# A change to a kernel

A Trainium2 kernel in Tile. Each change is traced through the code before it is run; then its result is given, and at the end why.

## The inputs

From the reference program:

~~~python
kernel_name = 'mk_gnn_preln_d1_gnn_r8_3109e3'
_drawn_inputs = setup_inputs
def setup_inputs(seed: int=0):
    np.random.seed(seed)
    _w = jnp.asarray
    def _rec_inputs():
        import jax
        import jax.numpy as jnp
        _gk = jax.random.key(seed)
        x = -0.0003713 + 1 * jax.random.normal(jax.random.fold_in(_gk, 1), (6250, 256), jnp.float32)
        _s = jax.random.randint(jax.random.fold_in(_gk, 2), (100000,), 0, 6250, jnp.int32)
        _d = jax.random.randint(jax.random.fold_in(_gk, 3), (100000,), 0, 6250, jnp.int32)
        _loop = jnp.arange(6250, dtype=jnp.int32)
        src = jnp.concatenate([_s, _d, _loop])
        dst = jnp.concatenate([_d, _s, _loop])
        _o = jnp.argsort(dst, stable=True)
        src = src[_o]
        dst = dst[_o]
        edge_attr_65 = 0.000166551 + 1.00014 * jax.random.normal(jax.random.fold_in(_gk, 11), (206250, 65), jnp.float32)
        return (x, src, dst, edge_attr_65)
    x, src, dst, edge_attr_65 = _rec_inputs()
    def _L0_gnn_setup():
        import jax, jax.numpy as jnp
        import numpy as np
        N_NODES = 6250
        N_EDGES = 100000
        D = 256
        F_EDGE = 64
        LN_EPS = 1e-05
        key = jax.random.key(seed)
        ks = jax.random.split(key, 12)
        s = 0.05
        return {'x': jax.random.normal(ks[0], (N_NODES, D), jnp.float32), 'edge_index': jax.random.randint(ks[1], (2, N_EDGES), 0, N_NODES, jnp.int64), 'edge_attr': jax.random.normal(ks[2], (N_EDGES, F_EDGE + 1), jnp.float32), 'W_e1': jax.random.normal(ks[3], (D, F_EDGE), jnp.float32) * s, 'b_e1': jnp.zeros((D,), jnp.float32), 'W_e2': jax.random.normal(ks[4], (D, D), jnp.float32) * s, 'b_e2': jnp.zeros((D,), jnp.float32), 'W_le': jax.random.normal(ks[5], (D, D), jnp.float32) * s, 'b_le': jnp.zeros((D,), jnp.float32), 'W_g1': jax.random.normal(ks[6], (D, D), jnp.float32) * s, 'b_g1': jnp.zeros((D,), jnp.float32), 'ln_g': jnp.ones((D,), jnp.float32), 'ln_b': jnp.zeros((D,), jnp.float32), 'W_g2': jax.random.normal(ks[7], (D, D), jnp.float32) * s, 'b_g2': jnp.zeros((D,), jnp.float32)}
    _L0_gnn_all = _L0_gnn_setup()
    _L0_gnn_in = {k: v for k, v in _L0_gnn_all.items() if k in ('W_e1', 'b_e1', 'W_e2', 'b_e2', 'W_le', 'b_le', 'W_g1', 'b_g1', 'ln_g', 'ln_b', 'W_g2', 'b_g2')}
    del _L0_gnn_all
    return {'x': x, 'src': src, 'dst': dst, 'edge_attr_65': edge_attr_65, 'L0_gnn_W_e1': _L0_gnn_in['W_e1'], 'L0_gnn_b_e1': _L0_gnn_in['b_e1'], 'L0_gnn_W_e2': _L0_gnn_in['W_e2'], 'L0_gnn_b_e2': _L0_gnn_in['b_e2'], 'L0_gnn_W_le': _L0_gnn_in['W_le'], 'L0_gnn_b_le': _L0_gnn_in['b_le'], 'L0_gnn_W_g1': _L0_gnn_in['W_g1'], 'L0_gnn_b_g1': _L0_gnn_in['b_g1'], 'L0_gnn_ln_g': _L0_gnn_in['ln_g'], 'L0_gnn_ln_b': _L0_gnn_in['ln_b'], 'L0_gnn_W_g2': _L0_gnn_in['W_g2'], 'L0_gnn_b_g2': _L0_gnn_in['b_g2']}
def setup_inputs(seed=0):
    import zlib
    import numpy as np
    out = dict(_drawn_inputs(seed))
    spreads = {'L0_gnn_b_e1': (0.0, 2.0),
     'L0_gnn_b_e2': (0.0, 0.445),
     'L0_gnn_b_le': (0.0, 0.1),
     'L0_gnn_b_g1': (0.0, 2.0),
     'L0_gnn_ln_g': (1.0, 0.2),
     'L0_gnn_ln_b': (0.0, 0.1),
     'L0_gnn_b_g2': (0.0, 0.1)}
    factors = {'edge_attr_65': 4.079, 'L0_gnn_W_e1': 4.893}
    for name, (base, spread) in spreads.items():
        noise = np.random.default_rng([zlib.crc32(name.encode()), seed]).standard_normal(out[name].shape)
        drawn = base * np.exp(spread * noise) if base else spread * noise
        out[name] = jnp.asarray(drawn.astype(out[name].dtype))
    for name, factor in factors.items():
        out[name] = (out[name] * factor).astype(out[name].dtype)
    return out
~~~

## The kernel

This version passes the check below.

~~~python
from collections import deque
from contextlib import ExitStack
import concourse.bass as bass
import concourse.tile as tile
from concourse import mybir
from concourse.masks import make_identity, make_lower_triangular
from concourse._compat import with_exitstack
F32 = mybir.dt.float32
I32 = mybir.dt.int32
AF = mybir.ActivationFunctionType
ALU = mybir.AluOpType
AX = mybir.AxisListType
PSUM = bass.MemoryType.PSUM
DRAM = bass.MemoryType.DRAM
P = 128
N = 6250
D = 256
F = 64
E = 206250
EPS = 1e-5
NW = -(-N // P)
S = 4
L = 6
W = 32
GE = S * L * P
NF = E // GE
NB = NF * L + 1
NT = NB * S
NG = NF + 1
NP = -(-NB // 2)
MARGIN = 1024
DEG = E // N
AHEAD = 8
CH = 4
assert DEG * N == E and NF * GE + S * P >= E
def group_of(b):
    return b // L
def blocks_of(g):
    return range(g * L, min((g + 1) * L, NB))
def windows_of(g):
    lo = (GE * g - MARGIN) // DEG
    hi = (GE * (g + 1) + MARGIN) // DEG
    return [w for w in range(NW) if w * P <= hi and (w + 1) * P > lo]
def groups_of(w):
    return [g for g in range(NG) if w in windows_of(g)]
def chunks():
    t = 0
    while t < NW:
        n = min(CH, N // P - t)
        if n <= 0:
            yield t, N - t * P, 1
            return
        yield t, P, n
        t += n
def rows(ap, t, p, n):
    return ap[t * P:t * P + p * n, :].rearrange("(t p) d -> p t d", p=p)
@with_exitstack
def gnn_kernel(ctx: ExitStack, tc: tile.TileContext, x, src_c, dst_c, dst_r, pol_c, raw_t, w_e1t, b_e1c,
               w_e2, b_e2c, w_let, b_le, w_g1t, b_g1, ln_gc, ln_bc, w_g2t, b_g2, out):
    nc = tc.nc
    const = ctx.enter_context(tc.tile_pool(name="const", bufs=1))
    dram = ctx.enter_context(tc.tile_pool(name="dram", bufs=1, space=DRAM))
    hb_d = dram.tile([N, D], F32, name="hb_d")
    def load(name, shape, src, eng):
        t = const.tile(shape, src.dtype, name=name)
        eng.dma_start(out=t, in_=src)
        return t
    def brow(name, v, eng):
        return load(name, [P, D], v.rearrange("(o d) -> o d", o=1).to_broadcast([P, D]), eng)
    def vec(w_t):
        return w_t.rearrange("(c p) n -> p c n", p=P)
    ident = const.tile([P, P], F32, name="ident")
    eps_t = const.tile([P, 1], F32, name="eps_t")
    we1_s = const.tile([P, D], F32, name="we1_s")
    wc_s = const.tile([P, 2, D], F32, name="wc_s")
    bc_s = const.tile([P, 2, D], F32, name="bc_s")
    h_s = const.tile([P, NW, D], F32, name="h_s")
    src_s = const.tile([P, NT], I32, name="src_s")
    pol_s = const.tile([P, NT], F32, name="pol_s")
    rel = const.tile([P, NT], F32, name="rel")
    base_b = const.tile([P, NG, S], F32, name="base_b")
    rowid = const.tile([P, NG], F32, name="rowid")
    iota_w = const.tile([P, W], F32, name="iota_w")
    iota_p = const.tile([P, P], F32, name="iota_p")
    ones = const.tile([P, P], F32, name="ones")
    bad_i = const.tile([1, 1], I32, name="bad_i")
    def node_stats(pool, p, t, row_of):
        mv = pool.tile([P, t, 2], F32, name=f"mv{t}")
        for i in range(t):
            st = pool.tile([P, 6], F32, name="st")
            nc.vector.bn_stats(st[:p], row_of(i))
            nc.vector.bn_aggr(mv[:p, i, :], st[:p])
        rs = pool.tile([P, t], F32, name=f"rs{t}")
        nc.scalar.activation(rs[:p], mv[:p, :, 1], AF.Sqrt, bias=eps_t[:p])
        nc.vector.reciprocal(rs[:p], rs[:p])
        return mv, rs
    def finish_nodes(nd, ps, w, n, aT):
        r = w * P
        def first():
            ph = ps()
            for c in range(2):
                nc.tensor.matmul(ph[:n, 0, :], aT[:, c, :n], wg1_s[:, c, :], start=c == 0, stop=c == 1)
            hs = nd.tile([P, D], F32, name="hs")
            nc.vector.tensor_add(hs[:n], ph[:n, 0, :], bg1_b[:n])
            mv, rs = node_stats(nd, n, 1, lambda i: hs[:n])
            nc.vector.tensor_scalar(hs[:n], hs[:n], mv[:n, 0, 0:1], rs[:n], op0=ALU.subtract, op1=ALU.mult)
            return hs
        def second(hs):
            pt = ps()
            for c in range(2):
                nc.tensor.transpose(pt[:, 0, c * P:c * P + n], hs[:n, c * P:(c + 1) * P], ident[:n, :n])
            nT = nd.tile([P, 2, P], F32, name="nT")
            for c in range(2):
                nc.scalar.activation(nT[:, c, :n], pt[:, 0, c * P:c * P + n], AF.Relu, bias=lnb_s[:, c:c + 1],
                                     scale=lng_s[:, c:c + 1])
            return nT
        def third(nT, xt):
            po = ps()
            for c in range(2):
                nc.tensor.matmul(po[:n, 0, :], nT[:, c, :n], wg2_s[:, c, :], start=c == 0, stop=c == 1)
            ot = nd.tile([P, D], F32, name="ot")
            nc.vector.tensor_add(ot[:n], po[:n, 0, :], bg2_b[:n])
            nc.vector.tensor_add(ot[:n], ot[:n], xt[:n])
            nc.sync.dma_start(out=out[bass.ds(r, n), :], in_=ot[:n])
        def load_x():
            xt = nd.tile([P, D], F32, name="xt3")
            nc.sync.dma_start(out=xt[:n], in_=x[bass.ds(r, n), :])
            return xt
        return first, second, third, load_x
    fast = ExitStack()
    fast.enter_context(tc.manual_schedule())
    with fast:
        nc.vector.memset(eps_t, EPS)
        nc.vector.memset(ones, 1.0)
        make_identity(nc, ident)
        nc.gpsimd.iota(iota_w, pattern=[[1, W]], base=0, channel_multiplier=0, allow_small_or_imprecise_dtypes=True)
        nc.gpsimd.iota(iota_p, pattern=[[1, P]], base=0, channel_multiplier=0, allow_small_or_imprecise_dtypes=True)
        p32 = const.tile([P, 1], F32, name="p32")
        for j in range(S):
            nc.gpsimd.iota(p32[j * W:(j + 1) * W], pattern=[[0, 1]], base=0, channel_multiplier=1,
                           allow_small_or_imprecise_dtypes=True)
        ble_b = brow("ble_b", b_le, nc.scalar)
        nc.scalar.dma_start(out=src_s, in_=src_c[:, :NT])
        be1_s = load("be1_s", [P, 2], b_e1c, nc.scalar)
        be2_s = load("be2_s", [P, 2], b_e2c, nc.scalar)
        for s in range(2):
            nc.scalar.dma_start(out=we1_s[s * F:(s + 1) * F, :], in_=w_e1t)
        with tc.tile_pool(name="p1", bufs=4) as p1:
            for t0, p, t in chunks():
                xt = p1.tile([P, CH, D], F32, name="xt")
                nc.sync.dma_start(out=xt[:p, :t], in_=rows(x, t0, p, t))
                mv, rs = node_stats(p1, p, t, lambda i: xt[:p, i, :])
                nm = p1.tile([P, CH], F32, name="nm")
                nc.vector.scalar_tensor_tensor(nm[:p, :t], mv[:p, :, 0], -1.0, rs[:p], op0=ALU.mult, op1=ALU.mult)
                for i in range(t):
                    nc.scalar.activation(h_s[:p, t0 + i, :], xt[:p, i, :], AF.Relu, bias=nm[:p, i:i + 1],
                                         scale=rs[:p, i:i + 1])
                hb = p1.tile([P, CH, D], F32, name="hb")
                for i in range(t):
                    nc.gpsimd.tensor_add(hb[:p, i, :], h_s[:p, t0 + i, :], ble_b[:p])
                nc.sync.dma_start(out=rows(hb_d, t0, p, t), in_=hb[:p, :t])
        wg1_s = load("wg1_s", [P, 2, D], vec(w_g1t), nc.scalar)
        wg2_s = load("wg2_s", [P, 2, D], vec(w_g2t), nc.scalar)
        bg1_b = brow("bg1_b", b_g1, nc.scalar)
        bg2_b = brow("bg2_b", b_g2, nc.scalar)
        lng_s = load("lng_s", [P, 2], ln_gc, nc.scalar)
        lnb_s = load("lnb_s", [P, 2], ln_bc, nc.scalar)
        with tc.tile_pool(name="w0", bufs=1) as w0, tc.tile_pool(name="ps0", bufs=2, space=PSUM) as ps0:
            we2_s = w0.tile([P, 2, D], F32, name="we2_s")
            nc.scalar.dma_start(out=we2_s, in_=vec(w_e2))
            wle_s = w0.tile([P, 2, D], F32, name="wle_s")
            nc.scalar.dma_start(out=wle_s, in_=vec(w_let))
            dst_i = w0.tile([P, NT], I32, name="dst_i")
            nc.scalar.dma_start(out=dst_i, in_=dst_c[:, :NT])
            nc.scalar.dma_start(out=pol_s, in_=pol_c[:, :NT])
            for k in range(2):
                pw = ps0.tile([P, D], F32, name="pw")
                for j in range(2):
                    nc.tensor.matmul(pw, we2_s[:, j, k * P:(k + 1) * P], wle_s[:, j, :], start=j == 0, stop=j == 1)
                nc.vector.tensor_copy(wc_s[:, k, :], pw)
            be2_b = w0.tile([P, 2, P], F32, name="be2_b")
            for j in range(2):
                nc.vector.tensor_copy(be2_b[:, j, :], be2_s[:, j:j + 1].to_broadcast([P, P]))
            pw = ps0.tile([P, D], F32, name="pw")
            for j in range(2):
                nc.tensor.matmul(pw, be2_b[:, j, :], wle_s[:, j, :], start=j == 0, stop=j == 1)
            for i in range(2):
                nc.vector.tensor_copy(bc_s[:, i, :], pw)
            nc.vector.tensor_scalar(pol_s, pol_s, 0.0, 1.0, op0=ALU.max, op1=ALU.min)
            nc.vector.tensor_scalar_add(pol_s, pol_s, 0.01)
            dst_f = w0.tile([P, NT], F32, name="dst_f")
            nc.vector.tensor_copy(dst_f, dst_i)
            pb = ps0.tile([P, NG, S], F32, name="pb")
            full = NF * L * S
            nc.tensor.matmul(pb[:, :NF, :], ones[0:1, :],
                             dst_f[0:1, :full].rearrange("o (g r) -> o g r", r=L * S)[:, :, :S], start=True, stop=True)
            nc.tensor.matmul(pb[:, NF, :], ones[0:1, :], dst_f[0:1, full:], start=True, stop=True)
            nc.vector.tensor_copy(base_b, pb)
            nc.vector.tensor_tensor(
                rel[:, :full].rearrange("p (g k j) -> p g k j", k=L, j=S),
                dst_f[:, :full].rearrange("p (g k j) -> p g k j", k=L, j=S),
                base_b[:, :NF, :].rearrange("p g (o j) -> p g o j", o=1).to_broadcast([P, NF, L, S]), ALU.subtract)
            nc.vector.tensor_tensor(rel[:, full:], dst_f[:, full:], base_b[:, NF, :], ALU.subtract)
            for j in range(S):
                q = slice(j * W, (j + 1) * W)
                nc.vector.tensor_scalar(rowid[q], base_b[q, :, j], p32[q], None, op0=ALU.add)
            ec = w0.tile([P, NT], F32, name="ec")
            nc.gpsimd.iota(ec[:, :full], pattern=[[GE, NF], [0, L * S]], base=GE // 2, channel_multiplier=0,
                           allow_small_or_imprecise_dtypes=True)
            nc.gpsimd.iota(ec[:, full:], pattern=[[0, S]], base=GE // 2 + NF * GE, channel_multiplier=0,
                           allow_small_or_imprecise_dtypes=True)
            far = w0.tile([P, 2], F32, name="far")
            off = w0.tile([P, NT], F32, name="off")
            nc.vector.scalar_tensor_tensor(ec, dst_f, float(DEG), ec, op0=ALU.mult, op1=ALU.subtract)
            nc.vector.tensor_reduce(far[:, 0:1], ec, axis=AX.X, op=ALU.max, apply_absolute_value=True)
            nc.vector.tensor_scalar_add(off, rel, -0.5 * (W - 1))
            nc.vector.tensor_reduce(far[:, 1:2], off, axis=AX.X, op=ALU.max, apply_absolute_value=True)
            bad = w0.tile([P, 2], F32, name="bad")
            nc.vector.tensor_scalar(bad[:, 0:1], far[:, 0:1], float(GE // 2 + MARGIN), None, op0=ALU.is_gt)
            nc.vector.tensor_scalar(bad[:, 1:2], far[:, 1:2], 0.5 * (W - 1), None, op0=ALU.is_gt)
            pq = ps0.tile([2, 1], F32, name="pq")
            nc.tensor.matmul(pq, bad, ones[:, 0:1], start=True, stop=True)
            bad2 = w0.tile([2, 1], F32, name="bad2")
            nc.vector.tensor_copy(bad2, pq)
            pq1 = ps0.tile([1, 1], F32, name="pq1")
            nc.tensor.matmul(pq1, bad2, ones[0:2, 0:1], start=True, stop=True)
            nc.vector.tensor_copy(bad_i, pq1)
        with tc.tile_pool(name="ld", bufs=3) as ld, tc.tile_pool(name="sel", bufs=2) as sel_p, \
                tc.tile_pool(name="e1", bufs=6) as e1_p, tc.tile_pool(name="hg", bufs=AHEAD + 2) as hg_p, \
                tc.tile_pool(name="msg", bufs=10) as msg_p, tc.tile_pool(name="ms", bufs=5) as ms_p, \
                tc.tile_pool(name="sel2", bufs=6) as sel2_p, tc.tile_pool(name="nd", bufs=2) as nd, \
                tc.tile_pool(name="pse", bufs=4, space=PSUM) as pse, \
                tc.tile_pool(name="psz", bufs=3, space=PSUM) as psz, \
                tc.tile_pool(name="psd", bufs=1, space=PSUM) as psd:
            raw, sel, e1, hg, msg, ms = {}, {}, {}, {}, {}, {}
            pds = {}
            NU = 2 * NB
            def load_pair(q):
                raw[q] = ld.tile([P, 512], F32, name="raw")
                nc.sync.dma_start(out=raw[q], in_=raw_t[q])
            def gather(u):
                if u >= NU:
                    return
                hg[u] = hg_p.tile([P, 2, D], F32, name="hg")
                for i in range(2):
                    t = 2 * u + i
                    nc.gpsimd.indirect_dma_start(
                        out=hg[u][:, i, :], out_offset=None, in_=hb_d,
                        in_offset=bass.IndirectOffsetOnAxis(ap=src_s[:, t:t + 1], axis=0))
            def select(g):
                n = len(blocks_of(g)) * S
                t = g * L * S
                sel[g] = sel_p.tile([P, L * S, W], F32, name="sel")
                nc.vector.tensor_tensor(
                    sel[g][:, :n, :], iota_w.rearrange("p (o w) -> p o w", o=1).to_broadcast([P, n, W]),
                    rel[:, t:t + n].rearrange("p (t o) -> p t o", o=1).to_broadcast([P, n, W]), ALU.is_equal)
            def first_layer(q):
                bs = [b for b in (2 * q, 2 * q + 1) if b < NB]
                for b in bs:
                    e1[b] = e1_p.tile([P, 2, 512], F32, name="e1")
                pe = {}
                for c in range(2):
                    for s, b in enumerate(bs):
                        pe[s, c] = pse.tile([P, 512], F32, name="pe")
                        nc.tensor.matmul(pe[s, c], we1_s[s * F:(s + 1) * F, c * P:(c + 1) * P],
                                         raw[q][s * F:(s + 1) * F, :], start=True, stop=True)
                for c in range(2):
                    for s, b in enumerate(bs):
                        nc.scalar.activation(e1[b][:, c, :], pe[s, c], AF.Relu, bias=be1_s[:, c:c + 1])
                raw.pop(q)
            def message(u):
                b, v = divmod(u, 2)
                pz = psz.tile([P, 2, D], F32, name="pz")
                for i in range(2):
                    k = (2 * v + i) * P
                    for c in range(2):
                        nc.tensor.matmul(pz[:, i, :], e1[b][:, c, k:k + P], wc_s[:, c, :], start=c == 0, stop=c == 1)
                nc.vector.tensor_add(pz, pz, bc_s)
                msg[u] = msg_p.tile([P, 2, D], F32, name="msg")
                for i in range(2):
                    nc.vector.scalar_tensor_tensor(msg[u][:, i, :], pz[:, i, :], pol_s[:, 2 * u + i:2 * u + i + 1],
                                                   hg[u][:, i, :], op0=ALU.mult, op1=ALU.add)
                nc.scalar.activation(msg[u], msg[u], AF.Relu)
                hg.pop(u)
                if v == 1:
                    e1.pop(b)
            def add_up(b):
                g = group_of(b)
                k = b - g * L
                if k == 0:
                    pds[g] = psd.tile([P, D], F32, name="pd")
                for j in range(S):
                    m = msg[2 * b + j // 2]
                    nc.tensor.matmul(pds[g][j * W:(j + 1) * W, :], sel[g][:, k * S + j, :], m[:, j % 2, :],
                                     start=k == 0, stop=b == blocks_of(g)[-1])
                msg.pop(2 * b)
                msg.pop(2 * b + 1)
                if b == blocks_of(g)[-1]:
                    ms[g] = ms_p.tile([P, D], F32, name="ms")
                    nc.scalar.activation(ms[g], pds.pop(g), AF.Copy)
                    sel.pop(g)
                    for w in range(NW):
                        if groups_of(w)[-1] == g:
                            node_work(w)
            chores = deque()
            def node_work(w):
                n = min(P, N - w * P)
                gs = groups_of(w)
                box = {}
                def ps():
                    return psz.tile([P, 2, D], F32, name="pz")
                def spread():
                    box["sel2"] = []
                    for g in gs:
                        s2 = sel2_p.tile([P, P], F32, name="s2")
                        nc.vector.tensor_scalar(s2, iota_p, rowid[:, g:g + 1], float(-w * P), op0=ALU.subtract,
                                                op1=ALU.is_equal)
                        box["sel2"].append(s2)
                    box["steps"] = None
                def gather_rows():
                    pa = ps()
                    for c in range(2):
                        o = pa[:, 0, c * P:c * P + n]
                        cs = slice(c * P, (c + 1) * P)
                        nc.tensor.matmul(o, h_s[:n, w, cs], ident[:n, :n], start=True, stop=False)
                        for i, g in enumerate(gs):
                            nc.tensor.matmul(o, ms[g][:, cs], box["sel2"][i][:, :n], start=False, stop=i == len(gs) - 1)
                    aT = nd.tile([P, 2, P], F32, name="aT")
                    if n == P:
                        nc.scalar.activation(aT, pa[:, 0, :].rearrange("p (c n) -> p c n", c=2), AF.Copy)
                    else:
                        for c in range(2):
                            nc.scalar.activation(aT[:, c, :n], pa[:, 0, c * P:c * P + n], AF.Copy)
                    box["steps"] = finish_nodes(nd, ps, w, n, aT)
                    box["xt"] = box["steps"][3]()
                def one():
                    box["hs"] = box["steps"][0]()
                def two():
                    box["nT"] = box["steps"][1](box["hs"])
                def three():
                    box["steps"][2](box["nT"], box["xt"])
                chores.extend([spread, gather_rows, one, two, three])
            def chore():
                if chores:
                    chores.popleft()()
            load_pair(0)
            load_pair(1)
            for u in range(AHEAD):
                gather(u)
            select(0)
            first_layer(0)
            for q in range(NP):
                bs = [b for b in (2 * q, 2 * q + 1) if b < NB]
                if q + 2 < NP:
                    load_pair(q + 2)
                if bs[0] % L == 0 and group_of(bs[0]) + 1 < NG:
                    select(group_of(bs[0]) + 1)
                us = [u for b in bs for u in (2 * b, 2 * b + 1)]
                for i, u in enumerate(us):
                    gather(u + AHEAD)
                    message(u)
                    if i == 1:
                        if q:
                            add_up(2 * q - 2)
                            add_up(2 * q - 1)
                        if q + 1 < NP:
                            first_layer(q + 1)
                    chore()
            for b in bs:
                add_up(b)
            while chores:
                chore()
    flag = nc.values_load(bad_i[0:1, 0:1], min_val=0, max_val=2 * P)
    with tc.If(flag > 0):
        any_order(tc, dram, locals())
def any_order(tc, dram, v):
    nc = tc.nc
    acc_d = dram.tile([N + P, D], F32, name="acc_d")
    h_s, hb_d, we1_s, wc_s, bc_s, be1_s, ident = (v[k] for k in ("h_s", "hb_d", "we1_s", "wc_s", "bc_s", "be1_s", "ident"))
    raw_t, src_c, dst_c, dst_r, pol_c = (v[k] for k in ("raw_t", "src_c", "dst_c", "dst_r", "pol_c"))
    T = 2 * S
    with tc.tile_pool(name="sc", bufs=1) as sc, tc.tile_pool(name="sk", bufs=2) as sk, \
            tc.tile_pool(name="sp1", bufs=1, space=PSUM) as sp1, tc.tile_pool(name="sp2", bufs=2, space=PSUM) as sp2:
        tri = sc.tile([P, P], F32, name="tri")
        make_lower_triangular(nc, tri, 1.0, diag=True)
        spare = sc.tile([P, 1], F32, name="spare")
        nc.gpsimd.iota(spare, pattern=[[0, 1]], base=N, channel_multiplier=1, allow_small_or_imprecise_dtypes=True)
        zero = sc.tile([P, D], F32, name="zero")
        nc.vector.memset(zero, 0.0)
        full = N // P
        nc.sync.dma_start(out=rows(acc_d, 0, P, full), in_=h_s[:, :full, :])
        nc.sync.dma_start(out=acc_d[full * P:N, :], in_=h_s[:N - full * P, full, :])
        nc.sync.dma_start(out=acc_d[N:N + P, :], in_=zero)
        with tc.For_i(0, NP, 1) as q:
            raw = sk.tile([P, 512], F32, name="raw_a")
            nc.sync.dma_start(out=raw, in_=raw_t[bass.ds(q, 1)].rearrange("o p n -> p (o n)"))
            src = sk.tile([P, T], I32, name="src_a")
            nc.sync.dma_start(out=src, in_=src_c[:, bass.ds(q * T, T)])
            pol = sk.tile([P, T], F32, name="pol_a")
            nc.sync.dma_start(out=pol, in_=pol_c[:, bass.ds(q * T, T)])
            nc.vector.tensor_scalar(pol, pol, 0.0, 1.0, op0=ALU.max, op1=ALU.min)
            nc.vector.tensor_scalar_add(pol, pol, 0.01)
            dst_i = sk.tile([P, T], I32, name="dst_a")
            nc.sync.dma_start(out=dst_i, in_=dst_c[:, bass.ds(q * T, T)])
            dst = sk.tile([P, T], F32, name="dstf_a")
            nc.vector.tensor_copy(dst, dst_i)
            dms = sk.tile([P, T], F32, name="dms_a")
            nc.vector.tensor_scalar(dms, dst, spare, None, op0=ALU.subtract)
            row_i = sk.tile([P, T * P], I32, name="row_a")
            nc.sync.dma_start(out=row_i, in_=dst_r[bass.ds(q, 1), :].to_broadcast([P, T * P]))
            row = sk.tile([P, T * P], F32, name="rowf_a")
            nc.vector.tensor_copy(row, row_i)
            e1 = sk.tile([P, 2, 2, 512], F32, name="e1_a")
            for s in range(2):
                for c in range(2):
                    pe = sp1.tile([P, 512], F32, name="pe_a")
                    nc.tensor.matmul(pe, we1_s[s * F:(s + 1) * F, c * P:(c + 1) * P], raw[s * F:(s + 1) * F, :],
                                     start=True, stop=True)
                    nc.scalar.activation(e1[:, s, c, :], pe, AF.Relu, bias=be1_s[:, c:c + 1])
            for t in range(T):
                s, k = divmod(t, S)
                hg = sk.tile([P, D], F32, name="hg_a")
                nc.gpsimd.indirect_dma_start(out=hg, out_offset=None, in_=hb_d,
                                             in_offset=bass.IndirectOffsetOnAxis(ap=src[:, t:t + 1], axis=0))
                same = sk.tile([P, P], F32, name="same_a")
                cnt = sk.tile([P, 1], F32, name="cnt_a")
                nc.vector.scalar_tensor_tensor(same, row[:, t * P:(t + 1) * P], dst[:, t:t + 1], tri,
                                               op0=ALU.is_equal, op1=ALU.mult, accum_out=cnt)
                to = sk.tile([P, 1], F32, name="to_a")
                nc.vector.scalar_tensor_tensor(to, cnt, 1.0, dms[:, t:t + 1], op0=ALU.is_equal, op1=ALU.mult)
                idx = sk.tile([P, 1], I32, name="idx_a")
                nc.vector.tensor_scalar(idx, to, spare, None, op0=ALU.add)
                pz = sp2.tile([P, D], F32, name="pz_a")
                for c in range(2):
                    nc.tensor.matmul(pz, e1[:, s, c, k * P:(k + 1) * P], wc_s[:, c, :], start=c == 0, stop=c == 1)
                z = sk.tile([P, D], F32, name="z_a")
                nc.vector.tensor_add(z, pz, bc_s[:, 0, :])
                nc.vector.scalar_tensor_tensor(z, z, pol[:, t:t + 1], hg, op0=ALU.mult, op1=ALU.add)
                nc.scalar.activation(z, z, AF.Relu)
                pd = sp2.tile([P, D], F32, name="pd_a")
                nc.tensor.matmul(pd, same, z, start=True, stop=True)
                m = sk.tile([P, D], F32, name="m_a")
                nc.scalar.activation(m, pd, AF.Copy)
                nc.gpsimd.indirect_dma_start(out=acc_d, out_offset=bass.IndirectOffsetOnAxis(ap=idx, axis=0),
                                             in_=m, in_offset=None, compute_op=ALU.add)
        def nodes(w, n):
            ac = sk.tile([P, D], F32, name="ac_a")
            nc.sync.dma_start(out=ac[:n], in_=acc_d[bass.ds(w * P, n), :])
            aT = sk.tile([P, 2, P], F32, name="aT_a")
            for c in range(2):
                pt = sp1.tile([P, P], F32, name="pt_a")
                nc.tensor.transpose(pt[:, :n], ac[:n, c * P:(c + 1) * P], ident[:n, :n])
                nc.scalar.activation(aT[:, c, :n], pt[:, :n], AF.Copy)
            one, two, three, load_x = v["finish_nodes"](sk, lambda: sp1.tile([P, 1, D], F32, name="ps_a"), w, n, aT)
            three(two(one()), load_x())
        with tc.For_i(0, full, 1) as w:
            nodes(w, P)
        nodes(full, N - full * P)
def kernel(x, src, dst, edge_attr_65, L0_gnn_W_e1, L0_gnn_b_e1, L0_gnn_W_e2, L0_gnn_b_e2, L0_gnn_W_le, L0_gnn_b_le,
           L0_gnn_W_g1, L0_gnn_b_g1, L0_gnn_ln_g, L0_gnn_ln_b, L0_gnn_W_g2, L0_gnn_b_g2):
    import numpy as np
    import concourse.bacc as bacc
    from concourse.bass_utils import run_bass_kernel_spmd
    def laid(a):
        return np.ascontiguousarray(np.asarray(a))
    def padded(a, n, fill):
        a = np.asarray(a)
        p = np.full((n,) + a.shape[1:], fill, a.dtype)
        p[:a.shape[0]] = a
        return p
    def tiles(a, fill):
        a = padded(a, NT * P, fill)
        a = a.reshape((NT, P) + a.shape[1:])
        o = np.empty_like(a)
        n = NF * L * S
        o[:n] = np.swapaxes(a[:n].reshape((NF, S, L) + a.shape[1:]), 1, 2).reshape(o[:n].shape)
        o[n:] = a[n:]
        return o
    def cols(v):
        return laid(np.asarray(v).reshape(2, P).T)
    def edge_cols(a, fill):
        return laid(padded(tiles(a, fill), NP * 2 * S, fill).T)
    attr = np.asarray(edge_attr_65)
    raw = padded(tiles(attr[:, 1:], 0), NP * 2 * S, 0).reshape(NP, 2, S * P, F)
    ins = {
        "x": laid(x),
        "src_c": edge_cols(src, 0),
        "dst_c": edge_cols(dst, N),
        "dst_r": padded(tiles(dst, N), NP * 2 * S, N).reshape(NP, 2 * S * P),
        "pol_c": edge_cols(attr[:, 0], 0),
        "raw_t": laid(raw.transpose(0, 1, 3, 2)).reshape(NP, P, S * P),
        "w_e1t": laid(np.asarray(L0_gnn_W_e1).T),
        "b_e1c": cols(L0_gnn_b_e1),
        "w_e2": laid(L0_gnn_W_e2),
        "b_e2c": cols(L0_gnn_b_e2),
        "w_let": laid(np.asarray(L0_gnn_W_le).T),
        "b_le": laid(L0_gnn_b_le),
        "w_g1t": laid(np.asarray(L0_gnn_W_g1).T),
        "b_g1": laid(L0_gnn_b_g1),
        "ln_gc": cols(L0_gnn_ln_g),
        "ln_bc": cols(L0_gnn_ln_b),
        "w_g2t": laid(np.asarray(L0_gnn_W_g2).T),
        "b_g2": laid(L0_gnn_b_g2),
    }
    nc = bacc.Bacc("TRN2", target_bir_lowering=False, num_devices=1)
    arrays = {f"in_{k}_dram": a for k, a in ins.items()}
    args = [nc.dram_tensor(k, a.shape, mybir.dt.from_np(a.dtype), kind="ExternalInput").ap()
            for k, a in arrays.items()]
    args.append(nc.dram_tensor("out_0_dram", (N, D), F32, kind="ExternalOutput").ap())
    with tile.TileContext(nc) as tc:
        gnn_kernel(tc, *args)
    r = run_bass_kernel_spmd(nc, [arrays], core_ids=[0])
    return r.results[0]["out_0_dram"]
~~~

## The check

Each version is built for the chip and then run in the instruction-level simulator with its race detector on. The run must end, and the outputs must be finite and agree with the reference within bounds. A version can fail by a data race, a semaphore race, a deadlock, NaN or inf, wrong values, a read of memory that it has not written, or a refusal by the build. The simulator fills memory that was never written with NaN and refuses most reads of bytes that still belong to an earlier tile. Tile gives a tile its slot at its first write; tiles of one tag take their slots in the order in which the code first writes them, while other ready work may be reordered; a deadlock over slots is found when the kernel is built.

## Change 1, to the kernel above

~~~diff
--- before.py
+++ after.py
@@ -105,10 +105,14 @@
             mv, rs = node_stats(nd, n, 1, lambda i: hs[:n])
             nc.vector.tensor_scalar(hs[:n], hs[:n], mv[:n, 0, 0:1], rs[:n], op0=ALU.subtract, op1=ALU.mult)
             return hs
-        def second(hs):
+        def second(hs, plain=False):
             pt = ps()
             for c in range(2):
-                nc.tensor.transpose(pt[:, 0, c * P:c * P + n], hs[:n, c * P:(c + 1) * P], ident[:n, :n])
+                if plain:
+                    nc.tensor.matmul(pt[:, 0, c * P:c * P + n], hs[:n, c * P:(c + 1) * P], ident[:n, :n],
+                                     start=True, stop=True)
+                else:
+                    nc.tensor.transpose(pt[:, 0, c * P:c * P + n], hs[:n, c * P:(c + 1) * P], ident[:n, :n])
             nT = nd.tile([P, 2, P], F32, name="nT")
             for c in range(2):
                 nc.scalar.activation(nT[:, c, :n], pt[:, 0, c * P:c * P + n], AF.Relu, bias=lnb_s[:, c:c + 1],
@@ -140,15 +144,35 @@
             nc.gpsimd.iota(p32[j * W:(j + 1) * W], pattern=[[0, 1]], base=0, channel_multiplier=1,
                            allow_small_or_imprecise_dtypes=True)
         ble_b = brow("ble_b", b_le, nc.scalar)
-        nc.scalar.dma_start(out=src_s, in_=src_c[:, :NT])
         be1_s = load("be1_s", [P, 2], b_e1c, nc.scalar)
         be2_s = load("be2_s", [P, 2], b_e2c, nc.scalar)
         for s in range(2):
             nc.scalar.dma_start(out=we1_s[s * F:(s + 1) * F, :], in_=w_e1t)
-        with tc.tile_pool(name="p1", bufs=4) as p1:
-            for t0, p, t in chunks():
-                xt = p1.tile([P, CH, D], F32, name="xt")
-                nc.sync.dma_start(out=xt[:p, :t], in_=rows(x, t0, p, t))
+        pro = ExitStack()
+        w0 = pro.enter_context(tc.tile_pool(name="w0", bufs=1))
+        ec = w0.tile([P, NT], F32, name="ec")
+        full = NF * L * S
+        nc.gpsimd.iota(ec[:, :full], pattern=[[GE, NF], [0, L * S]], base=GE // 2, channel_multiplier=0,
+                       allow_small_or_imprecise_dtypes=True)
+        nc.gpsimd.iota(ec[:, full:], pattern=[[0, S]], base=GE // 2 + NF * GE, channel_multiplier=0,
+                       allow_small_or_imprecise_dtypes=True)
+        we2_s = w0.tile([P, 2, D], F32, name="we2_s")
+        nc.scalar.dma_start(out=we2_s, in_=vec(w_e2))
+        wle_s = w0.tile([P, 2, D], F32, name="wle_s")
+        nc.scalar.dma_start(out=wle_s, in_=vec(w_let))
+        dst_i = w0.tile([P, NT], I32, name="dst_i")
+        with tc.tile_pool(name="p1", bufs=4) as p1, tc.tile_pool(name="p1x", bufs=6) as p1x:
+            parts = list(chunks())
+            xts = {}
+            def load_rows(k):
+                if k < len(parts):
+                    t0, p, t = parts[k]
+                    xts[k] = p1x.tile([P, CH, D], F32, name="xt")
+                    nc.sync.dma_start(out=xts[k][:p, :t], in_=rows(x, t0, p, t))
+            for k in range(5):
+                load_rows(k)
+            for k, (t0, p, t) in enumerate(parts):
+                xt = xts.pop(k)
                 mv, rs = node_stats(p1, p, t, lambda i: xt[:p, i, :])
                 nm = p1.tile([P, CH], F32, name="nm")
                 nc.vector.scalar_tensor_tensor(nm[:p, :t], mv[:p, :, 0], -1.0, rs[:p], op0=ALU.mult, op1=ALU.mult)
@@ -158,21 +182,19 @@
                 hb = p1.tile([P, CH, D], F32, name="hb")
                 for i in range(t):
                     nc.gpsimd.tensor_add(hb[:p, i, :], h_s[:p, t0 + i, :], ble_b[:p])
+                load_rows(k + 5)
                 nc.sync.dma_start(out=rows(hb_d, t0, p, t), in_=hb[:p, :t])
+                if k == 5:
+                    nc.scalar.dma_start(out=dst_i, in_=dst_c[:, :NT])
+                    nc.scalar.dma_start(out=pol_s, in_=pol_c[:, :NT])
+                    nc.scalar.dma_start(out=src_s, in_=src_c[:, :NT])
         wg1_s = load("wg1_s", [P, 2, D], vec(w_g1t), nc.scalar)
         wg2_s = load("wg2_s", [P, 2, D], vec(w_g2t), nc.scalar)
         bg1_b = brow("bg1_b", b_g1, nc.scalar)
         bg2_b = brow("bg2_b", b_g2, nc.scalar)
         lng_s = load("lng_s", [P, 2], ln_gc, nc.scalar)
         lnb_s = load("lnb_s", [P, 2], ln_bc, nc.scalar)
-        with tc.tile_pool(name="w0", bufs=1) as w0, tc.tile_pool(name="ps0", bufs=2, space=PSUM) as ps0:
-            we2_s = w0.tile([P, 2, D], F32, name="we2_s")
-            nc.scalar.dma_start(out=we2_s, in_=vec(w_e2))
-            wle_s = w0.tile([P, 2, D], F32, name="wle_s")
-            nc.scalar.dma_start(out=wle_s, in_=vec(w_let))
-            dst_i = w0.tile([P, NT], I32, name="dst_i")
-            nc.scalar.dma_start(out=dst_i, in_=dst_c[:, :NT])
-            nc.scalar.dma_start(out=pol_s, in_=pol_c[:, :NT])
+        with tc.tile_pool(name="ps0", bufs=2, space=PSUM) as ps0:
             for k in range(2):
                 pw = ps0.tile([P, D], F32, name="pw")
                 for j in range(2):
@@ -191,7 +213,6 @@
             dst_f = w0.tile([P, NT], F32, name="dst_f")
             nc.vector.tensor_copy(dst_f, dst_i)
             pb = ps0.tile([P, NG, S], F32, name="pb")
-            full = NF * L * S
             nc.tensor.matmul(pb[:, :NF, :], ones[0:1, :],
                              dst_f[0:1, :full].rearrange("o (g r) -> o g r", r=L * S)[:, :, :S], start=True, stop=True)
             nc.tensor.matmul(pb[:, NF, :], ones[0:1, :], dst_f[0:1, full:], start=True, stop=True)
@@ -204,11 +225,6 @@
             for j in range(S):
                 q = slice(j * W, (j + 1) * W)
                 nc.vector.tensor_scalar(rowid[q], base_b[q, :, j], p32[q], None, op0=ALU.add)
-            ec = w0.tile([P, NT], F32, name="ec")
-            nc.gpsimd.iota(ec[:, :full], pattern=[[GE, NF], [0, L * S]], base=GE // 2, channel_multiplier=0,
-                           allow_small_or_imprecise_dtypes=True)
-            nc.gpsimd.iota(ec[:, full:], pattern=[[0, S]], base=GE // 2 + NF * GE, channel_multiplier=0,
-                           allow_small_or_imprecise_dtypes=True)
             far = w0.tile([P, 2], F32, name="far")
             off = w0.tile([P, NT], F32, name="off")
             nc.vector.scalar_tensor_tensor(ec, dst_f, float(DEG), ec, op0=ALU.mult, op1=ALU.subtract)
@@ -225,6 +241,7 @@
             pq1 = ps0.tile([1, 1], F32, name="pq1")
             nc.tensor.matmul(pq1, bad2, ones[0:2, 0:1], start=True, stop=True)
             nc.vector.tensor_copy(bad_i, pq1)
+        pro.close()
         with tc.tile_pool(name="ld", bufs=3) as ld, tc.tile_pool(name="sel", bufs=2) as sel_p, \
                 tc.tile_pool(name="e1", bufs=6) as e1_p, tc.tile_pool(name="hg", bufs=AHEAD + 2) as hg_p, \
                 tc.tile_pool(name="msg", bufs=10) as msg_p, tc.tile_pool(name="ms", bufs=5) as ms_p, \
@@ -233,11 +250,14 @@
                 tc.tile_pool(name="psz", bufs=3, space=PSUM) as psz, \
                 tc.tile_pool(name="psd", bufs=1, space=PSUM) as psd:
             raw, sel, e1, hg, msg, ms = {}, {}, {}, {}, {}, {}
+            now = [0]
+            def way():
+                return sum(now[0] >= k for k in (40, 80, 120, 162))
             pds = {}
             NU = 2 * NB
-            def load_pair(q):
+            def load_pair(q, eng):
                 raw[q] = ld.tile([P, 512], F32, name="raw")
-                nc.sync.dma_start(out=raw[q], in_=raw_t[q])
+                eng.dma_start(out=raw[q], in_=raw_t[q])
             def gather(u):
                 if u >= NU:
                     return
@@ -250,6 +270,16 @@
             def select(g):
                 n = len(blocks_of(g)) * S
                 t = g * L * S
+                if g >= 54:
+                    sel[g] = sel_p.tile([P, L * S, P], F32, name="selw", bufs=2)
+                    nc.vector.memset(sel[g], 0.0)
+                    for j in range(S):
+                        nc.vector.tensor_tensor(
+                            sel[g][:, j:n:S, j * W:(j + 1) * W],
+                            iota_w.rearrange("p (o w) -> p o w", o=1).to_broadcast([P, n // S, W]),
+                            rel[:, t + j:t + n:S].rearrange("p (t o) -> p t o", o=1).to_broadcast([P, n // S, W]),
+                            ALU.is_equal)
+                    return
                 sel[g] = sel_p.tile([P, L * S, W], F32, name="sel")
                 nc.vector.tensor_tensor(
                     sel[g][:, :n, :], iota_w.rearrange("p (o w) -> p o w", o=1).to_broadcast([P, n, W]),
@@ -291,6 +321,10 @@
                     pds[g] = psd.tile([P, D], F32, name="pd")
                 for j in range(S):
                     m = msg[2 * b + j // 2]
+                    if g >= 54:
+                        nc.tensor.matmul(pds[g], sel[g][:, k * S + j, :], m[:, j % 2, :], start=k == 0 and j == 0,
+                                         stop=b == blocks_of(g)[-1] and j == S - 1)
+                        continue
                     nc.tensor.matmul(pds[g][j * W:(j + 1) * W, :], sel[g][:, k * S + j, :], m[:, j % 2, :],
                                      start=k == 0, stop=b == blocks_of(g)[-1])
                 msg.pop(2 * b)
@@ -336,23 +370,24 @@
                 def one():
                     box["hs"] = box["steps"][0]()
                 def two():
-                    box["nT"] = box["steps"][1](box["hs"])
+                    box["nT"] = box["steps"][1](box["hs"], way() > 0)
                 def three():
                     box["steps"][2](box["nT"], box["xt"])
                 chores.extend([spread, gather_rows, one, two, three])
             def chore():
                 if chores:
                     chores.popleft()()
-            load_pair(0)
-            load_pair(1)
+            load_pair(0, nc.sync)
+            load_pair(1, nc.sync)
             for u in range(AHEAD):
                 gather(u)
             select(0)
             first_layer(0)
             for q in range(NP):
                 bs = [b for b in (2 * q, 2 * q + 1) if b < NB]
-                if q + 2 < NP:
-                    load_pair(q + 2)
+                now[0] = q
+                if q + 2 < NP and way() != 3:
+                    load_pair(q + 2, nc.sync)
                 if bs[0] % L == 0 and group_of(bs[0]) + 1 < NG:
                     select(group_of(bs[0]) + 1)
                 us = [u for b in bs for u in (2 * b, 2 * b + 1)]
@@ -360,11 +395,15 @@
                     gather(u + AHEAD)
                     message(u)
                     if i == 1:
+                        if q + 1 < NP and way() == 2:
+                            first_layer(q + 1)
                         if q:
                             add_up(2 * q - 2)
                             add_up(2 * q - 1)
-                        if q + 1 < NP:
+                        if q + 1 < NP and way() != 2:
                             first_layer(q + 1)
+                        if q + 2 < NP and way() == 3:
+                            load_pair(q + 2, nc.scalar)
                     chore()
             for b in bs:
                 add_up(b)
~~~

### Trace

1. Hunks, in order.
 - `second(hs, plain=False)`: a matmul against `ident` may replace the transpose into `pt`.
 - Prologue: `src_s` load moved; `w0` opened early through `pro`; `ec`, `we2_s`, `wle_s`, `dst_i` moved up; new pool `p1x` (6 bufs, tag `xt`) with `load_rows` five chunks ahead; `dst_i`, `pol_s`, `src_s` loads at `k == 5`.
 - `ps0` block: its copies of those lines removed; `pro.close()` after it.
 - `way()` from `now[0]`; `load_pair(q, eng)`.
 - `select`: for `g >= 54`, tag `selw` [128, 24, 128], zeroed and then filled by strided writes.
 - `add_up`: for `g >= 54`, full-width matmuls into `pd`.
 - `two` passes `way() > 0`; the main loop moves `first_layer` for way 2 and `load_pair` for way 3.

2. Constants: NW=49, GE=3072, NF=67, NB=403, NT=1612, NG=68, NP=202. The last window has 106 rows. Way 1 is q 40..79, way 2 is 80..119, way 3 is 120..161, way 4 is 162..201.

3. Plain path. `matmul(pt[:, 0, c*P:c*P+n], hs[:n, c*P:(c+1)*P], ident[:n, :n])` gives `lhsT.T @ rhs` = hs block transposed, [128, n]. With n=106, K=106 and the output is [128,106]; `ident` is F32 like `hs`. Does the c=1 `start=True` damage c=0? By the Trainium skill's PSUM page it clears bits over the bank, not data, and nothing accumulates into c=0 afterwards. The activations read both halves intact. `any_order` calls `two(one())`, so the default keeps the transpose there.

4. Prologue chunks: 12 of four tiles, then (48, 106, 1), so 13. Loads 0..4 precede the loop; trip k loads k+5. At k=0 tile 5 takes the sixth slot. At k=1 tile 6 reuses the slot of tile 0, whose bn_stats and activations were traced in trip 0. At k=7 tile 12 is loaded; at k=8 `if k < len(parts)` skips. Sync issues load k+5 before the store of `hb` k, and for its slot that load waits only for trip k-1. No cycle exists. `xts.pop(k)` always finds its key.

5. Moved writes. `ec` is written by two iotas covering [0:1608] and [1608:1612], before `scalar_tensor_tensor(ec, dst_f, ...)` reads it. `full` is now defined before every use. `dst_i`, `pol_s`, `src_s` are loaded at k=5 (13 trips, so it occurs); the readers are the copy to `dst_f`, the clamp on `pol_s`, and the first gathers, all later in the code. `we2_s` and `wle_s` are loaded before the `pw` matmuls. These waits come from Tile's tracking of tile accesses.

6. Pool nesting: `w0` opens, `p1`/`p1x` open and close, `ps0` opens and closes, then `w0` closes. That is last-in first-out. `wg1_s` and its neighbours are drawn from `const` while `w0` is open; tiles are symbolic and get addresses at scheduling, so no printed line forbids it. The allocator's internals are not printed.

7. Space. `const`: 5664 for ident, eps, we1, wc, bc; h_s 50176; src/pol/rel 3*6464=19392; base_b 1088; rowid 288; iota_w, iota_p, ones 1152; bad_i and p32 64; ble 1024; be1 and be2 64; wg1 and wg2 4096; bg1 and bg2 2048; lng and lnb 64. Total 85120.
 Prologue: `w0` 31072, `p1` 4*(4096+192)=17152, `p1x` 24576. With `const` this is 157920.
 Main: ld 6144, sel 6144, selw 2*12288=24576, e1 24576, hg 20480, msg 20480, ms 5120, sel2 3072, nd 10432, total 121024. With `const`: 206144. The Trainium skill's SBUF page gives about 208 KiB usable. It fits by about 6,700 bytes.
 PSUM stays at 4+3+1 banks.

8. `selw` shapes. For g=54, n=24 and `j:24:4` gives 6 = n//S; `rel[:, t+j:t+24:4]` gives 6. For g=67, n=4 and t=1608: each slice gives one, and `rel` ends at 1612 = NT. The memset writes all 24x128 elements, so no matmul reads unwritten bytes. The tensor_tensor writes follow on the same engine and overlap it; Tile orders that WAW.

9. Full-width accumulation. Old: tile j adds 32 rows at partitions 32j. New: the lhsT columns 32j..32j+31 hold the same mask and the others are zero, so the other rows gain 0 times finite messages. `start=k == 0 and j == 0` clears all four quadrants once; starting at each j would have wiped sums, but this condition does not. For g=67, k=0 and j=3 stops. The output [128,256] is 1 KiB, inside one bank. The switch is consistent, since select(54) at q=159 and add_up(324) both test g.

10. Slot question on `sel`: select(m+1) at q=3m is traced before add_up(6m-2) and add_up(6m-1), which still read sel[m-1], with two slots. Does the vector engine then block forever? For `selw` at q=165: the memset for g=56 waits for PE to finish add_up(329). PE first runs message(us0), one chore and message(us1), needing three `pz` slots. Their former readers were traced before the select, so they drain. Besides constants such as `ident` and `wg1_s`, PE's part of a chore at i=0 reads only earlier vector or scalar results. PE therefore reaches add_up, whose messages were made at q=164. No cycle.

11. Way 2 at such a boundary, q=81: PE meets first_layer(82) before add_up(160) and add_up(161). It needs raw[82], loaded on sync at q=80; four `pe` slots, freed by the relus of first_layer(81) queued on scalar at q=80; and e1 slots are needed by the later relus only. None of PE's needs sits behind the blocked select. At q=80 itself raw[81] came at q=79. `msg` holds 6 of 10 at that point and e1 at most 4 of 6.

12. Way 3: at q=120, `load_pair(122, nc.scalar)` follows first_layer(121), whose raw was loaded at q=119. Slot reuse is from raw[119], read at q=118. At q=161 pair 163 is loaded; at q=162 pair 164 comes from sync. Every pair 2..201 is loaded exactly once, and for q >= 1 first_layer(q+1) always has its raw from trip q-1. The DMA waits on PE through Tile's slot dependency, so queue change alone creates no race.

13. Weighing. No data race, unfilled read or lost sum emerged. The riskiest new access is the 128-column matmul on `selw`, closed by `nc.vector.memset(sel[g], 0.0)` and `start=k == 0 and j == 0`. The riskiest resource is SBUF at 206144 of about 212,800 bytes, with the `bufs=2` argument on a tile and the allocator unseen. The forecast is that the version passes; a build refusal is the likeliest alternative.

Verdict before the run: it passes the check (chance of passing: 89 in 100).

### Result

The version passed the check. It also gave the right result on a Trainium2 chip.

## Why change 1 passed

A near version deadlocked:

~~~text
DeadlockException: Deadlock detected!
Tile selw_17544 (needed by I-17545, InstMemset from kernel.py::275) is waiting for a slot of tag 'selw' (without tag= or offset=, a tile's tag is its name) of pool 'sel' (bufs=1); all of that tag's slots are held by selw_17212.
Tile hg_17614 (needed by I-17617, InstDMACopy from kernel.py::267) is waiting for a slot of tag 'hg' (without tag= or offset=, a tile's tag is its name) of pool 'hg' (bufs=10); all of that tag's slots are held by hg_17344, hg_17367, hg_17416, hg_17433, hg_17450, hg_17467, hg_17508, hg_17525, hg_17550, hg_17567.
[cut]
~~~

From that version to this one:

~~~diff
--- before.py
+++ after.py
@@ -272,5 +272,5 @@
                 t = g * L * S
                 if g >= 54:
-                    sel[g] = sel_p.tile([P, L * S, P], F32, name="selw", bufs=1)
+                    sel[g] = sel_p.tile([P, L * S, P], F32, name="selw", bufs=2)
                     nc.vector.memset(sel[g], 0.0)
                     for j in range(S):
~~~

The place most easily broken is the slot count of `selw`. At q = 3m the loop calls `select(m + 1)` before the same trip's `add_up(2 * q - 2)` and `add_up(2 * q - 1)`, the last readers of `sel[m - 1]`, while `sel[m]` is needed for the whole group. Two slots suffice. At q=165 the memset for group 56 waits for `add_up(329)`, whose messages were computed at q=164, ahead of that memset on the Vector queue. `bufs=2` keeps this right.

With `bufs=1`, `select(54)` at q=159 takes the only slot. At q=162 the memset for group 55 waits for group 54, which is released after `add_up(329)` at q=165. The messages of blocks 324 to 329 need Vector additions written after that memset under `manual_schedule()`, so neither can go first. The message shows this: `selw_17544` waits on `selw_17212`, very likely groups 55 and 54. The ten held `hg` tiles follow, since only `message` reads them.

The rule, that a slot is free only after its tile's last reader and that a wait must not sit ahead of work the reader needs, comes from the code and the message. The original kernel's `sel` tag has the same order, protected by its pool's `bufs=2`.

The trace in hindsight. The forecast was right. Step 10 decided it: with two slots the Vector memset waits only for `add_up` calls whose messages were already issued. The trace never counted one slot, and step 13 ranked the `selw` matmul and SBUF space above the slot wait that the near version exposed. The result settles the doubts of steps 6 and 13: the build accepts `w0` held open across `const` loads, the `bufs=2` argument on a tile, and the total of 206144 bytes. Those two steps rested on allocator code that is not printed.

To carry over. When a tile is allocated ahead of use under a fixed issue order, count the tiles of its tag still live at that line, and check that the last reader of the slot to be reused needs nothing issued behind the allocating write on the same engine.
